# A change to a kernel

A Trainium2 kernel in raw Bass. Each change is traced through the code before it is run; then its result is given, and at the end why.

## The inputs

From the reference program:

~~~python
kernel_name = 'mk_macaron_d2_jaxref_r8_c91a48'
~~~

The reference program's inputs, by name, type and shape:

~~~text
L0_attn_x: float32 [2, 1024, 256]
L0_attn_w_qkv: float32 [6144, 256]
L0_attn_w_out: float32 [256, 2048]
L0_ffn_w_gate_up: float32 [2048, 256]
L0_ffn_w_proj: float32 [256, 1024]
L1_attn_W_Q: float32 [256, 256]
L1_attn_W_K: float32 [256, 256]
L1_attn_W_V: float32 [256, 256]
L1_ffn_gate_w: float32 [8, 256]
L1_ffn_gate_b: float32 [8]
L1_ffn_W1: float32 [8, 128, 256]
L1_ffn_W2: float32 [8, 256, 128]
L1_ffn_W3: float32 [8, 128, 256]
L1_ffn_Ws1: float32 [128, 256]
L1_ffn_Ws2: float32 [256, 128]
L1_ffn_Ws3: float32 [128, 256]
~~~

## The kernel

This version passes the check below. Parts that the changes do not touch are left out, as marked.

~~~python
import math
import numpy as np
import concourse.bass as bass
from concourse import mybir
from concourse.alu_op_type import AluOpType as ALU
B, S, D = 2, 1024, 256
P = 128
TT = S // P
DC = D // P
HALF = 512
NHALF = S // HALF
TPH = HALF // P
# ... lines 13 to 23 left out
def shape_tables():
# ... lines 25 to 40 left out
    xpos = np.stack(rows, 0).transpose(2, 0, 1, 3).astype(f).copy()
# ... lines 42 to 50 left out
    def __init__(self, sem, per_b=0, per_pair=0):
        self.sem, self.per_b, self.per_pair = sem, per_b, per_pair
# ... lines 53 to 55 left out
def build_program(nc, x, w_qkv, w_out, w_gu, w_proj, W_Q, W_K, W_V, gate_w, gate_b, W1, W2, W3, Ws1, Ws2, Ws3,
# ... lines 57 to 70 left out
    ident = sb("ident", [P, P], f32)
# ... lines 72 to 164 left out
    Pm = sb("Pm", [P, 2, S], f32)
    PT_hi = sb("PT_hi", [P, 2, TT, 2 * P], f32r)
    PT_lo = sb("PT_lo", [P, 2, TT, 2 * P], f32r)
    QK_hi = sb("QK_hi", [P, 2, 2, S], f32r)
    QK_lo = sb("QK_lo", [P, 2, 2, S], f32r)
    V_hi = sb("V_hi", [P, TT, 2 * HD], f32r)
    V_lo = sb("V_lo", [P, TT, 2 * HD], f32r)
    aT_hi = sb("aT_hi", [P, 3, DC, 2 * HD], f32r)
    aT_lo = sb("aT_lo", [P, 3, DC, 2 * HD], f32r)
    oT_hi = sb("oT_hi", [P, 2, D], f32r)
    oT_lo = sb("oT_lo", [P, 2, D], f32r)
    O_hi = sb("O_hi", [P, 2, 2 * P], f32r)
    O_lo = sb("O_lo", [P, 2, 2 * P], f32r)
    rp_a = sb("rp_a", [P, 2, HALF], f32)
    rp_q = sb("rp_q", [P, 2, HALF], f32)
    place["at"] = max(place["at"], top_stage)
    rp_s = sb("rp_s", [P, 2, HALF], f32)
    rp_b = sb("rp_b", [P, 2, HALF], f32)
    nmax = sb("nmax", [P, 16], f32)
    nbias = sb("nbias", [P, 16], f32)
    rsum = sb("rsum", [P, 16], f32)
    rinv = sb("rinv", [P, 16], f32)
    early_att = place["at"]
    a_raw = sb("a_raw", [P, 3, 2, D], f32)
    o_raw = sb("o_raw", [P, DC, 2 * HD], f32)
    rope = sb("rope", [P, 2, S], f32)
    top_att = place["at"]
    assert top_stage <= early_att
    assert max(top_setup, top_ffn, top_moe, top_ret, top_att) <= nc.sbuf_usable_end, \
        [t - nc.sbuf_usable_end for t in (top_setup, top_ffn, top_moe, top_ret, top_att)]
    def fl(ap):
        return ap.bitcast(f32)
    FFN_X = [0, TT + HEADS * TT]
    ATT_X = TT
    MOE_X = [FFN_X[1] + TT, FFN_X[1] + TT + NX * TT + TT]
    RET_X = MOE_X[0] + NX * TT
    X_ALL = MOE_X[1] + NX * TT
    LN_X = [FFN_X[0], ATT_X, FFN_X[1], MOE_X[0], RET_X, MOE_X[1]]
    NLN = len(LN_X)
    def x_final(l, t):
        if l in (4, NLN):
            return MOE_X[l // NLN] + TPH * down_no[NX - 1, t // TPH] + t % TPH + 1
        return LN_X[l] - TT + t + 1
    LN_BANKS = {(1, 1): (0, 1), (2, 0): (0, 1)}
    SLOTS = 2 * TT
    FIRST = 2
    MIDDLE = {2: ("v", 2), 3: ("qk", 1, 2), 4: ("qk", 1, 3), 5: ("qk", 1, 0), 6: ("op", 0), 7: ("op", 1), 8: ("qk", 1, 1),
              9: ("op", 2), 10: ("qk", 0, 2), 11: ("op", 3), 12: ("qk", 0, 3), 13: ("qk", 0, 0), 14: ("op", 4), 15: ("op", 5),
              16: ("qk", 0, 1), 17: ("op", 6)}
    BEHIND_PV = {3: ("wo", 0), 7: ("wT", 1), 9: ("wT", 0), 11: ("wT", 2)}
    END = {17: [("v", 0), ("op", 7)]}
    PRE = [("wT", 1), ("wT", 0), ("wT", 2), ("qk", 0, 2), ("qk", 0, 0), ("v", 0), ("qk", 0, 3), ("qk", 0, 1)]
    PRE_BANK = [0, 1, 7, 2, 3, 7, 4, 5]
    PRE_QK = [item for item in PRE if item[0] == "qk"]
# ... lines 219 to 224 stand in the diff
        return [MIDDLE[z]] if not (last and for_next(MIDDLE[z])) else []
    def behind_pv(z, last):
        return [BEHIND_PV[z]] if z in BEHIND_PV and not (last and for_next(BEHIND_PV[z])) else []
    def at_end(z, last):
        return [item for item in END.get(z, []) if not (last and for_next(item))]
    def numbered(last):
        order = [item for z in range(FIRST, SLOTS + FIRST) for item in middle(z, last) + behind_pv(z, last) + at_end(z, last)]
        kinds = [item[0] for item in order]
        return {item: (i, sum(k in ("wo", "wT", "v") for k in kinds[:i]), kinds[:i].count("op")) for i, item in enumerate(order)}
    place, place_last = numbered(False), numbered(True)
    N_SIDE, N_SIDE_LAST = len(place), len(place_last)
    N_OUT = SLOTS // 2
    N_SPLIT, N_SPLIT_LAST = (sum(i[0] in ("wo", "wT", "v") for i in p) for p in (place, place_last))
    PRE_SPLIT = 4
    from contextlib import ExitStack
    ctx = ExitStack()
    with ctx:
        def signal(name, per_b=0, per_pair=0):
            return Signal(ctx.enter_context(nc.semaphore(name)), per_b + per_pair * PAIRS, per_pair)
        two_banks = [ctx.enter_context(nc.psum_tensor(f"banks{i}", [P, 2 * HALF], f32)) for i in range(4)]
        bank = [two_banks[i // 2][:, (i % 2) * HALF:(i % 2 + 1) * HALF] for i in range(8)]
        consts_in = signal("consts_in")
        QUANT = [(0, NG_GU // 2), (NG_GU // 2, NG_GU), (NG_GU, NG)]
        w_in, w_abs, w_bf16, w_sign, quant_step = (
            [signal(f"{n}{i}") for i in range(len(QUANT))] for n in ("w_in", "w_abs", "w_bf16", "w_sign", "quant_step"))
        N_QUANT = 9
        identb_made, gw_split = signal("identb_made"), signal("gw_split")
        setup_T, setup_copied, setup_copied_v = signal("setup_T"), signal("setup_copied"), signal("setup_copied_v")
        x_in = signal("x_in", 16)
        x_out = signal("x_out", 2 * 16)
        x_added = signal("x_added", X_ALL)
        x_added.per_pair = SLOTS
        N_LN_STEPS = 6
        ln_stats, ln_step = signal("ln_stats", NLN * TT), signal("ln_step", NLN * NHALF * N_LN_STEPS)
        ln_var, ln_rstd = signal("ln_var", NLN * NHALF), signal("ln_rstd", NLN * NHALF)
        xn_ready = signal("xn_ready", NLN * TT)
        xT_psum, xT_hi_done, xT_done = (signal(n, NLN * NHALF * DC) for n in ("xT_psum", "xT_hi_done", "xT_done"))
        NS = NHALF * FT
        gate_ready, up_ready, silu_done, h_ready, h_hi_done, h_lo_done, h_sq_done = (
            signal(n, 2 * NS) for n in ("gate_ready", "up_ready", "silu_done", "h_ready", "h_hi_done", "h_lo_done", "h_sq_done"))
        sq_added, SQ_ADDS = signal("sq_added", 2 * NHALF * (FT - 1)), NHALF * (FT - 1)
        down_ready, ms_ready, inv_ready = (signal(n, 2 * TT) for n in ("down_ready", "ms_ready", "inv_ready"))
        moe_in = [signal(f"moe_in{i}", NX * 48) for i in range(2)]
        mo_wT, mo_whi = signal("mo_wT", 2 * NX * 2), signal("mo_whi", 2 * NX * 2)
        mo_wlo = signal("mo_wlo", 2 * NX * 2)
        lgT_psum, lgT_copied = signal("lgT_psum", 2 * NHALF), signal("lgT_copied", 2 * NHALF)
        mo_logits, router_step, router_exp = signal("mo_logits", 2), signal("router_step", 2 * 20), signal("router_exp", 2)
        mo_gate, mo_up, mo_silu, mo_h_ready, mo_hi_done, mo_lo_done = (
            signal(n, 2 * NX * NHALF) for n in ("mo_gate", "mo_up", "mo_silu", "mo_h_ready", "mo_hi_done", "mo_lo_done"))
# ... lines 274 to 293 left out
        s_ready, max_done, bias_done, exp_done, rinv_done = (
            signal(n, 0, SLOTS) for n in ("s_ready", "max_done", "bias_done", "exp_done", "rinv_done"))
        pT_psum, pT_hi_done, pT_lo_done = (signal(n, 0, 2 * SLOTS) for n in ("pT_psum", "pT_hi_done", "pT_lo_done"))
        pv_ready, o_hi_done, o_lo_done = (signal(n, 0, SLOTS // 2) for n in ("pv_ready", "o_hi_done", "o_lo_done"))
# ... lines 298 to 324 left out
        def _(sp):
            sp.dma_start(ident[:], t_ident).then_inc(consts_in.sem, 16)
# ... lines 327 to 399 left out
        def _(pool):
# ... lines 401 to 405 left out
            with pool.Fori(0, B) as b:
# ... lines 407 to 437 left out
                def rope_step(j0, cos_made, pair, r, k):
# ... lines 439 to 444 left out
                    part = QK_hi[:, r, k // 2, half * HALF:(half + 1) * HALF]
                    nc.gpsimd.tensor_tensor(QK_lo[:, r, k // 2, half * HALF:(half + 1) * HALF], rp_q[:, i, :], fl(part),
# ... lines 447 to 494 left out
        def _(act):
            copy = ACT.Copy
# ... lines 497 to 500 left out
            for i, (g0, g1) in enumerate(QUANT):
                raw = raw_gu[:, g0:g1, :] if i < 2 else raw_p[:]
                nc.scalar.activation(q_sign[:, g0:g1, :], raw, ACT.Sign).then_inc(w_sign[i].sem, 1)
                nc.scalar.activation(q_w[:, g0:g1, :], raw, copy).then_inc(w_bf16[i].sem, 1)
            def ln_hi(b, l, half):
                for c in range(DC):
                    act.wait_ge(xT_psum.sem, xT_psum.at(b, l * LN_GROUPS + half * DC + c + 1))
                    nc.scalar.activation(xT_hi[:, c, half * HALF:(half + 1) * HALF], bank[LN_BANKS.get((l, half), (6, 7))[c]],
                                         copy).then_inc(xT_hi_done.sem, 1)
            act.wait_ge(consts_in.sem, 64)
            nc.scalar.activation(identb[:], ident[:], copy).then_inc(identb_made.sem, 1)
            act.wait_ge(setup_T.sem, 1)
            nc.scalar.activation(gwT_hi[:].rearrange("p c e -> p (c e)"), bank[2][:, 0:DC * NE], copy).then_inc(setup_copied.sem, 1)
            ln_hi(0, 0, 0)
            for i, (c, r0) in enumerate(SETUP_GU):
                act.wait_ge(setup_T.sem, 1 + i + 1)
                nc.scalar.activation(WguT[:, c, r0 * P:(r0 + 4) * P], bank[SETUP_BANK[i % 4]].bitcast(bf16)[:, 0:HALF],
                                     copy).then_inc(setup_copied.sem, 1)
            for i in range(1, N_WP, 2):
                act.wait_ge(setup_T.sem, 1 + N_GU + i + 1)
                nc.scalar.activation(WpT[:, 2 * i:2 * i + 2, :].rearrange("p a d -> p (a d)"), bank[SETUP_BANK[i]].bitcast(bf16)[:, 0:HALF],
                                     copy).then_inc(setup_copied.sem, 1)
            with act.Fori(0, B) as b:
                def ffn(f, l):
# ... lines 525 to 530 left out
                    def hi(s):
                        act.wait_ge(h_ready.sem, h_ready.at(b, f * NS + s + 1))
                        nc.scalar.activation(hT_hi[:, s // FT, s % FT, :], ff_h[:, s % 2, :], copy).then_inc(h_hi_done.sem, 1)
                    def square(s):
                        half, ht = s // FT, s % FT
                        if ht > 2:
                            act.wait_ge(sq_added.sem, sq_added.at(b, f * SQ_ADDS + half * (FT - 1) + ht - 2))
                        to = ff_sq[:, s % 2, :] if ht else sq_sum[:, half, 0, :]
                        nc.scalar.activation(to, ff_h[:, s % 2, :], ACT.Square).then_inc(h_sq_done.sem, 1)
                    for s in range(NS):
                        silu(s)
                        if s:
                            hi(s - 1)
                            square(s - 1)
                        if s == 3:
                            ln_hi(b, l, 1)
                        if s == NS - 3:
                            ln_hi(b, l + 1, 0)
                    hi(NS - 1)
                    square(NS - 1)
                    if f == 0:
                        for i in range(PRE_EARLY):
                            first_part(i + 1, None, bank[PRE_BANK[i]], PRE[i])
                    else:
                        expert_weights_hi(0, 0)
                        expert_weights_hi(0, 1)
                def first_part(count, pair, src, item):
                    act.wait_ge(misc_ready.sem, misc_ready.at(b, count, pair))
                    if item[0] == "wo":
                        to = oT_hi[:].rearrange("p r d -> p (r d)")
                    elif item[0] == "wT":
                        to = aT_hi[:, item[1]].rearrange("p c o -> p (c o)")
                    else:
                        to = V_hi[:, 2 * item[1]:2 * item[1] + 2, :].rearrange("p t o -> p (t o)")
                    nc.scalar.activation(to, src, copy).then_inc(misc_hi.sem, 1)
                def v_hi(count, pair, i):
                    act.wait_ge(v_psum.sem, v_psum.at(b, count, pair))
                    nc.scalar.activation(V_hi[:, 2 * i:2 * i + 2, :].rearrange("p t o -> p (t o)"), bank[6],
                                         copy).then_inc(v_hi_done.sem, 1)
                def rope_shift_step(count, j0, pair, k, src):
                    i = j0 % 2
                    act.wait_ge(misc_ready.sem, misc_ready.at(b, count, pair))
                    if j0 >= 2:
                        act.wait_ge(rope_b.sem, rope_b.at(b, j0 - 1, pair))
                    nc.scalar.activation(rp_s[0:64, i, :], src[64:128, :], copy).then_inc(rope_shift.sem, 1)
                    nc.scalar.activation(rp_s[64:128, i, :], src[0:64, :], copy).then_inc(rope_shift.sem, 1)
                def rope_hi(j0, pair, r, k):
                    act.wait_ge(rope_sum.sem, rope_sum.at(b, j0 + 1, pair))
                    half = k % 2
                    nc.scalar.activation(QK_hi[:, r, k // 2, half * HALF:(half + 1) * HALF], rp_q[:, j0 % 2, :],
                                         copy).then_inc(qk_hi.sem, 1)
                def exponentials(z, n):
                    act.wait_ge(bias_done.sem, bias_done.at(b, z + 1, n))
# ... lines 584 to 595 stand in the diff
                        count = len(PRE) + work[item][0] + 1
                        if item[0] == "qk":
                            rope_shift_step(count, 4 + QK_ORDER.index(item), n, item[2], bank[7])
                        elif item[0] != "op":
                            first_part(count, n, bank[7], item)
                    waiting = None
                    for z in range(FIRST, SLOTS + FIRST):
# ... lines 603 to 609 stand in the diff
                            rope_hi(4 + QK_ORDER.index(waiting), n, waiting[1], waiting[2])
                        if z in PV_AT:
                            w = PV_AT[z]
                            act.wait_ge(pv_ready.sem, pv_ready.at(b, w + 1, n))
                            nc.scalar.activation(O_hi[:, w % 2, :], bank[6][:, 0:2 * P], copy).then_inc(o_hi_done.sem, 1)
                        if z == SLOTS + FIRST - 1 and last:
                            ln_hi(b, 2, 0)
# ... lines 617 to 623 stand in the diff
                        for item in at_end(z, last):
                            side_work(item)
                            if item == ("v", 0):
                                v_hi(3, n, 1)
                        if z == FIRST:
                            v_hi(2, n, 3)
                def attention():
                    def ahead(i):
                        item = PRE[i]
                        if item[0] == "qk":
                            rope_shift_step(i + 1, PRE_QK.index(item), None, item[2], bank[PRE_BANK[i]])
                        else:
                            first_part(i + 1, None, bank[PRE_BANK[i]], item)
                    ahead(2)
                    ahead(3)
                    ahead(4)
                    ahead(5)
                    ln_hi(b, 1, 1)
                    rope_hi(0, None, 0, PRE_QK[0][2])
                    rope_hi(1, None, 0, PRE_QK[1][2])
                    ahead(6)
                    v_hi(1, None, 1)
                    rope_hi(2, None, 0, PRE_QK[2][2])
                    ahead(7)
                    for z in range(FIRST):
                        exponentials(z, None)
                    rope_hi(3, None, 0, PRE_QK[3][2])
                    probs_hi(0, None)
                    with act.Fori(0, PAIRS - 1) as n:
                        attention_pair(n, False)
                    attention_pair(PAIRS - 1, True)
                def expert_weights_hi(m, e):
                    n = 2 * (m * NX + e)
                    act.wait_ge(mo_wT.sem, mo_wT.at(b, n + 1))
                    nc.scalar.activation(w13_hi[:, e % LAG].rearrange("p a c i -> p (a c i)"), bank[6], copy).then_inc(mo_whi.sem, 1)
                    act.wait_ge(mo_wT.sem, mo_wT.at(b, n + 2))
                    nc.scalar.activation(w2_hi[:, e % LAG, :], bank[7][:, 0:D], copy).then_inc(mo_whi.sem, 1)
                def experts(m, l):
                    def silu_hi(e, half):
                        i = up_no[e, half]
                        u = m * len(UPS) + i
                        act.wait_ge(mo_gate.sem, mo_gate.at(b, u + 1))
                        if i >= 2:
                            act.wait_ge(mo_h_ready.sem, mo_h_ready.at(b, u - 1))
                        nc.scalar.activation(mo_s[:, i % 2, :], bank[2 * (i % 2)], ACT.Silu).then_inc(mo_silu.sem, 1)
                        act.wait_ge(mo_h_ready.sem, mo_h_ready.at(b, u + 1))
                        nc.scalar.activation(mT_hi[:, e % LAG, half * HALF:(half + 1) * HALF], mo_h[:, i % 2, :],
                                             copy).then_inc(mo_hi_done.sem, 1)
                    def logits_copy(half):
                        act.wait_ge(lgT_psum.sem, lgT_psum.at(b, m * NHALF + half + 1))
                        nc.scalar.activation(lgT[:, half * HALF:(half + 1) * HALF], bank[4 + half][0:NE, :], copy).then_inc(lgT_copied.sem, 1)
# ... lines 675 to 695 left out
                def retention_weights_hi(part):
                    act.wait_ge(ret_in.sem, ret_in.at(b, 16 * 3))
                    nc.scalar.activation(r_hi[:, part].rearrange("p c o -> p (c o)"), r_raw[:, part].rearrange("p c o -> p (c o)"),
                                         copy).then_inc(r_hi_done.sem, 1)
                def retention_weights_rotated(part):
                    act.wait_ge(r_lo_done.sem, r_lo_done.at(b, 2))
                    of, to = ((r_hi, r_rot_hi), (r_lo, r_rot_lo))[part]
                    for m in range(2):
                        src = fl(of[:, m]).rearrange("p c (i two) -> p c i two", two=2)
                        dst = to[:, m].rearrange("p c (i two) -> p c i two", two=2)
                        nc.scalar.activation(dst[:, :, :, 0], src[:, :, :, 1], copy, scale=-1.0).then_inc(r_rot_done.sem, 1)
                        nc.scalar.activation(dst[:, :, :, 1], src[:, :, :, 0], copy).then_inc(r_rot_done.sem, 1)
                def retention(l):
                    def q_hi(k):
                        m, oc, half = RET_QK[k]
                        act.wait_ge(r_sum.sem, r_sum.at(b, k + 1))
                        nc.scalar.activation(rq_hi[:, m, oc, half * HALF:(half + 1) * HALF], ra_[:, k % 2, :], copy).then_inc(r_qhi.sem, 1)
                    def v_hi(t):
                        act.wait_ge(r_v_ready.sem, r_v_ready.at(b, t + 1))
                        nc.scalar.activation(rv_hi[:, t, :], bank[4 + t % 4][:, 0:D], copy).then_inc(r_vhi.sem, 1)
# ... lines 716 to 726 left out
                    for i, (nh, mt, c0) in enumerate(RET_STEPS):
# ... lines 728 to 730 left out
                        nc.scalar.activation(at_hi[:, mt, c0:], ra_[:, i % 2, c0:], copy).then_inc(r_athi.sem, 1)
# ... lines 732 to 741 left out
        def _(dve):
# ... lines 743 to 778 left out
            def part(i, n, q):
# ... lines 780 to 784 left out
            for i in range(len(QUANT)):
                dve.wait_ge(w_abs[i].sem, 1)
                nc.vector.tensor_reduce(part(i, 0, q_sum), part(i, 0, q_abs), AX, ALU.add).then_inc(quant_step[i].sem, 1)
            for i in range(len(QUANT)):
                nc.vector.tensor_scalar(part(i, 0, q_scale), part(i, 1, q_sum), 1.0 / GROUP, None, ALU.mult).then_inc(quant_step[i].sem, 1)
            for i in range(len(QUANT)):
                nc.vector.tensor_scalar(part(i, 0, q_scale2), part(i, 2, q_scale), 1e-8, None, ALU.max).then_inc(quant_step[i].sem, 1)
            for i in range(len(QUANT)):
                nc.vector.tensor_scalar(part(i, 0, q_thr), part(i, 3, q_scale2), 0.5 + 1 / 512, None, ALU.mult).then_inc(quant_step[i].sem, 1)
# ... lines 794 to 797 left out
            def mask(i):
                nc.vector.tensor_tensor(part(i, 0, q_mask), part(i, 0, q_abs), over_groups(part(i, 4, q_thr)),
                                        ALU.is_gt).then_inc(quant_step[i].sem, 1)
            def size(i):
                nc.vector.tensor_tensor(part(i, 0, q_size), part(i, 5, q_mask), over_groups(part(i, 0, q_scale2)),
                                        ALU.mult).then_inc(quant_step[i].sem, 1)
            def signed(i):
                dve.wait_ge(w_sign[i].sem, 1)
                nc.vector.tensor_tensor(part(i, 0, q_what), part(i, 6, q_size), part(i, 0, q_sign), ALU.mult).then_inc(quant_step[i].sem, 1)
            def difference(i):
                dve.wait_ge(w_bf16[i].sem, 1)
                nc.vector.tensor_tensor(part(i, 0, q_diff), part(i, 7, q_what), part(i, 0, q_w), ALU.subtract).then_inc(quant_step[i].sem, 1)
            def straight_through(i):
                nc.vector.tensor_tensor(part(i, 0, q_out), part(i, 0, q_w), part(i, 8, q_diff), ALU.add).then_inc(quant_step[i].sem, 1)
# ... lines 812 to 832 left out
            with dve.Fori(0, B) as b:
# ... lines 834 to 879 left out
                                expert_weights_lo(0, 1)
                    ln_variance(b, l, 1)
                    for s in range(NS):
                        product(s)
                        if s:
                            lo(s - 1)
                        if s == 0:
                            ln_normalise(b, l, 1)
                        if s == 3:
                            ln_lo(b, l, 1)
                        if s == FT + 1:
                            down(0)
                            ln_variance(b, l + 1, 0)
                        if s == FT + 2:
                            ln_normalise(b, l + 1, 0)
                        if s == NS - 3:
                            ln_lo(b, l + 1, 0)
                    lo(NS - 1)
                    if f == 0:
                        for i in range(PRE_EARLY):
                            second_part(i + 1, None, bank[PRE_BANK[i]], PRE[i])
                    else:
                        expert_weights_lo(0, 0)
                    down(1)
                def second_part(made, pair, src, item):
                    dve.wait_ge(misc_hi.sem, misc_hi.at(b, made, pair))
                    if item[0] == "wo":
                        to, of = (x[:].rearrange("p r d -> p (r d)") for x in (oT_lo, oT_hi))
                    elif item[0] == "wT":
                        to, of = (x[:, item[1]].rearrange("p c o -> p (c o)") for x in (aT_lo, aT_hi))
                    else:
                        to, of = (x[:, 2 * item[1]:2 * item[1] + 2, :].rearrange("p t o -> p (t o)") for x in (V_lo, V_hi))
                    nc.vector.tensor_tensor(to, src, fl(of), ALU.subtract).then_inc(misc_read.sem, 1)
                def v_lo(count, pair, i):
                    dve.wait_ge(v_hi_done.sem, v_hi_done.at(b, count, pair))
                    to, of = (x[:, 2 * i:2 * i + 2, :].rearrange("p t o -> p (t o)") for x in (V_lo, V_hi))
                    nc.vector.tensor_tensor(to, bank[6], fl(of), ALU.subtract).then_inc(v_lo_done.sem, 1)
                def rope_cos(j0, pair, k, src):
                    half = k % 2
                    dve.wait_ge(rope_shift.sem, rope_shift.at(b, 2 * (j0 + 1), pair))
                    nc.vector.tensor_tensor(rp_a[:, j0 % 2, :], src, rope[:, 0, half * HALF:(half + 1) * HALF],
                                            ALU.mult).then_inc(misc_read.sem, 1)
                def maximum(z, n):
                    q = z % SLOTS
                    dve.wait_ge(s_ready.sem, s_ready.at(b, z + 1, n))
                    nc.vector.tensor_reduce(nmax[:, q:q + 1], two_banks[z % 2][:], AX, ALU.max,
                                            negate=True).then_inc(max_done.sem, 1)
                    dve.wait_ge(max_done.sem, max_done.at(b, z + 1, n))
                    nc.vector.tensor_scalar(nbias[:, q:q + 1], nmax[:, q:q + 1], SM_SCALE, None, ALU.mult).then_inc(bias_done.sem, 1)
                def sum_inverse(z, n):
# ... lines 930 to 940 stand in the diff
                    for j in range(2):
                        q = 2 * w + j
                        t = q % TT
                        nc.vector.scalar_tensor_tensor(X[:, t, :], bank[7][:, j * D:(j + 1) * D], rinv[:, q:q + 1],
                                                       X[:, t, :], ALU.mult, ALU.add).then_inc(x_added.sem, 1)
                        if last and q >= TT:
                            ln_statistics(b, 2, t)
                def attention_pair(n, last):
                    work = place_last if last else place
                    def side_work(item):
                        if item[0] == "qk":
                            rope_cos(4 + QK_ORDER.index(item), n, item[2], bank[7])
                        elif item[0] == "op":
                            add_head(item[1], len(PRE) + work[item][0] + 1, n, last)
                        else:
                            second_part(PRE_SPLIT + work[item][1] + 1, n, bank[7], item)
                    for z in range(FIRST, SLOTS + FIRST):
                        if z < SLOTS or not last:
                            maximum(z, n)
                        if z - 1 < SLOTS or not last:
                            sum_inverse(z - 1, n)
                        for item in middle(z, last):
                            side_work(item)
                        if z in PV_AT:
                            w = PV_AT[z]
                            dve.wait_ge(o_hi_done.sem, o_hi_done.at(b, w + 1, n))
                            nc.vector.tensor_tensor(O_lo[:, w % 2, :], bank[6][:, 0:2 * P], fl(O_hi[:, w % 2, :]),
                                                    ALU.subtract).then_inc(o_lo_done.sem, 1)
                        if z == SLOTS + FIRST - 1 and last:
                            ln_lo(b, 2, 0)
# ... lines 971 to 977 stand in the diff
                            ln_normalise(b, 2, 0)
                        for item in at_end(z, last):
                            side_work(item)
                            if item == ("v", 0):
                                v_lo(3, n, 1)
                        if z == FIRST:
                            v_lo(2, n, 3)
                def attention():
                    def ahead(i):
                        item = PRE[i]
                        if item[0] == "qk":
                            rope_cos(PRE_QK.index(item), None, item[2], bank[PRE_BANK[i]])
                        else:
                            second_part(1 + sum(before[0] != "qk" for before in PRE[:i]), None, bank[PRE_BANK[i]], item)
                    def rope_add(j):
                        dve.wait_ge(misc_read.sem, misc_read.at(b, PRE.index(PRE_QK[j]) + 1))
                        dve.wait_ge(rope_b.sem, rope_b.at(b, j + 1))
                        if j >= 2:
                            dve.wait_ge(qk_lo.sem, qk_lo.at(b, j - 1))
                        nc.vector.tensor_tensor(rp_q[:, j % 2, :], rp_a[:, j % 2, :], rp_b[:, j % 2, :], ALU.add).then_inc(rope_sum.sem, 1)
                    def rope_lo(j):
                        _, r, k = PRE_QK[j]
                        part = (slice(None), r, k // 2, slice(k % 2 * HALF, (k % 2 + 1) * HALF))
                        dve.wait_ge(qk_hi.sem, qk_hi.at(b, j + 1))
                        nc.vector.tensor_tensor(QK_lo[part], rp_q[:, j % 2, :], fl(QK_hi[part]), ALU.subtract).then_inc(qk_lo.sem, 1)
                    ln_variance(b, 1, 1)
                    ahead(2)
                    ln_normalise(b, 1, 1)
                    ahead(3)
                    ahead(4)
                    ln_lo(b, 1, 1)
                    rope_add(0)
                    rope_add(1)
                    ahead(5)
                    rope_lo(0)
                    rope_lo(1)
                    ahead(6)
                    rope_add(2)
                    rope_lo(2)
                    v_lo(1, None, 1)
                    ahead(7)
                    for z in range(FIRST):
                        maximum(z, None)
                    rope_add(3)
                    rope_lo(3)
                    sum_inverse(0, None)
                    probs_lo(0, None)
                    with dve.Fori(0, PAIRS - 1) as n:
                        attention_pair(n, False)
                    attention_pair(PAIRS - 1, True)
# ... lines 1028 to 1125 left out
                def retention_weights_lo(part):
                    dve.wait_ge(r_hi_done.sem, r_hi_done.at(b, part + 1))
                    nc.vector.tensor_tensor(r_lo[:, part].rearrange("p c o -> p (c o)"), r_raw[:, part].rearrange("p c o -> p (c o)"),
                                            fl(r_hi[:, part].rearrange("p c o -> p (c o)")), ALU.subtract).then_inc(r_lo_done.sem, 1)
# ... lines 1130 to 1208 left out
        def _(pe):
# ... lines 1210 to 1214 left out
            def transpose_x(b, l, half):
                for c in range(DC):
                    for j in range(TPH):
# ... lines 1218 to 1220 left out
                        last = nc.tensor.transpose(bank[LN_BANKS.get((l, half), (6, 7))[c]][:, j * P:(j + 1) * P],
                                                   XN[:, t, c * P:(c + 1) * P], ident[:])
                    last.then_inc(xT_psum.sem, 1)
            pe.wait_ge(consts_in.sem, 64)
            for c in range(DC):
                last = nc.tensor.transpose(bank[2][:, c * NE:(c + 1) * NE], gw_raw[:, c * P:(c + 1) * P], ident[0:NE, 0:NE])
# ... lines 1227 to 1246 left out
            with pe.Fori(0, B) as b:
# ... lines 1248 to 1302 left out
                        for i in range(PRE_EARLY):
                            weights(PRE[i][1], bank[PRE_BANK[i]])
                    else:
                        x_ready(l + 1, 0)
                        expert_weights(0, 0)
                    down(1)
                def weights(m, to):
                    for c in range(DC):
                        for r in range(2):
                            last = nc.tensor.transpose(to[:, (c * 2 + r) * P:(c * 2 + r + 1) * P],
                                                       a_raw[:, m, r, c * P:(c + 1) * P], ident[:])
                    last.then_inc(misc_ready.sem, 1)
                def out_weights():
                    for r in range(2):
                        for c in range(DC):
                            last = nc.tensor.transpose(bank[7][:, r * D + c * P:r * D + (c + 1) * P],
                                                       o_raw[:, c, r * HD:(r + 1) * HD], ident[:])
                    last.then_inc(misc_ready.sem, 1)
                def project(r, k, to):
                    m, half = k // 2, k % 2
                    cols, head = slice(half * HALF, (half + 1) * HALF), slice(r * HD, (r + 1) * HD)
                    for c in range(DC):
                        last = split3(to, aT_hi[:, m, c, head], aT_lo[:, m, c, head], xT_hi[:, c, cols], xT_lo[:, c, cols],
                                      c == 0, c == DC - 1)
                    last.then_inc(misc_ready.sem, 1)
                def values(i, to, ready):
                    for t in (2 * i, 2 * i + 1):
                        rows = slice(t * P, (t + 1) * P)
                        for c in range(DC):
                            last = split3(to[:, t % 2 * 2 * HD:(t % 2 + 1) * 2 * HD], xT_hi[:, c, rows], xT_lo[:, c, rows],
                                          aT_hi[:, 2, c, :], aT_lo[:, 2, c, :], c == 0, c == DC - 1)
                    last.then_inc(ready.sem, 1)
                def out_project(w):
                    r = w // (TT // 2)
                    for j in range(2):
                        q = slice(j * P, (j + 1) * P)
                        last = split3(bank[7][:, j * D:(j + 1) * D], O_hi[:, w % 2, q], O_lo[:, w % 2, q], oT_hi[:, r, :], oT_lo[:, r, :],
                                      True, True)
                    last.then_inc(misc_ready.sem, 1)
                QK_READY = {0: 3, TPH: 4, TT: 7, TT + TPH: 8, SLOTS: 8 + 3}
                def scores_of(z, n):
                    r, q = z % SLOTS // TT, slice(z % TT * P, (z % TT + 1) * P)
                    if z in QK_READY:
                        pe.wait_ge(qk_lo.sem, qk_lo.at(b, QK_READY[z], n))
                    if z >= 2:
                        pe.wait_ge(exp_done.sem, exp_done.at(b, z - 1, n))
                    for half in range(NHALF):
                        if z < FIRST and n is None and half == 0:
                            continue
                        cols = slice(half * HALF, (half + 1) * HALF)
# ... lines 1353 to 1368 stand in the diff
                    def side_work(item):
                        at, _, outs = work[item]
                        pe.wait_ge(misc_read.sem, misc_read.at(b, len(PRE) + at - outs, n))
                        pe.wait_ge(x_added.sem, x_added.at(b, ATT_X + 2 * outs, n))
                        if item[0] == "wo":
                            pe.wait_ge(o_in.sem, o_in.at(b, 16, n))
                            out_weights()
                        elif item[0] == "wT":
                            pe.wait_ge(a_in.sem, a_in.at(b, 2 * 48, n))
                            weights(item[1], bank[7])
                        elif item[0] == "qk":
                            project(item[1], item[2], bank[7])
                        elif item[0] == "v":
                            values(item[1], bank[7], misc_ready)
                        else:
                            pe.wait_ge(o_lo_done.sem, o_lo_done.at(b, item[1] + 1, n))
                            out_project(item[1])
                    def times_v(w):
                        hw = slice(w // (TT // 2) * HD, (w // (TT // 2) + 1) * HD)
                        if w:
                            pe.wait_ge(o_lo_done.sem, o_lo_done.at(b, w, n))
                        else:
                            pe.wait_ge(v_lo_done.sem, v_lo_done.at(b, 2, n))
                            pe.wait_ge(misc_read.sem, misc_read.at(b, len(PRE) + 1, n))
                        for kt in range(TT):
                            if kt % 4 == 0:
                                pe.wait_ge(pT_lo_done.sem, pT_lo_done.at(b, 4 * w + 3 + kt // 4, n))
                            done = split3(bank[6][:, 0:2 * P], V_hi[:, kt, hw], V_lo[:, kt, hw], PT_hi[:, w % 2, kt, :], PT_lo[:, w % 2, kt, :],
                                          kt == 0, kt == TT - 1)
                        done.then_inc(pv_ready.sem, 1)
                    for z in range(FIRST, SLOTS + FIRST):
                        if z < SLOTS or not last:
                            scores_of(z, n)
                        for item in middle(z, last):
                            side_work(item)
                        if z in PV_AT:
                            times_v(PV_AT[z])
                        if z == SLOTS + FIRST - 1 and last:
                            transpose_x(b, 2, 0)
# ... lines 1408 to 1414 stand in the diff
                                pe.wait_ge(o_lo_done.sem, o_lo_done.at(b, SLOTS // 2, n))
                                values(1, bank[6], v_psum)
                        if z == FIRST:
                            pe.wait_ge(v_lo_done.sem, v_lo_done.at(b, 1, n))
                            values(3, bank[6], v_psum)
                def attention(l):
                    x_ready(l, 0)
                    for i, item in enumerate(PRE):
                        if i < PRE_EARLY:
                            continue
                        if 3 <= i <= 4:
                            pe.wait_ge(x_added.sem, x_added.at(b, ATT_X + i - 4))
                        if 3 <= i <= 5:
                            pe.wait_ge(misc_read.sem, misc_read.at(b, i - 2))
                        if item[0] == "wT":
                            weights(item[1], bank[PRE_BANK[i]])
                        elif item[0] == "qk":
                            project(item[1], item[2], bank[PRE_BANK[i]])
                        else:
                            values(item[1], bank[PRE_BANK[i]], misc_ready)
                        if i == 5:
                            pe.wait_ge(misc_read.sem, misc_read.at(b, PRE_EARLY))
                            transpose_x(b, l, 1)
                            values(1, bank[6], v_psum)
                            x_ready(l, 1)
                    pe.wait_ge(qk_lo.sem, qk_lo.at(b, 2))
                    for z in range(FIRST):
                        q, cols = slice(z * P, (z + 1) * P), slice(0, HALF)
                        split3(two_banks[z][:, cols], QK_hi[:, 0, 0, q], QK_lo[:, 0, 0, q], QK_hi[:, 0, 1, cols], QK_lo[:, 0, 1, cols], True, True)
                    for z in range(FIRST):
                        scores_of(z, None)
                    transpose_probs(0, None)
                    with pe.Fori(0, PAIRS - 1) as n:
                        attention_pair(n, False)
                    attention_pair(PAIRS - 1, True)
                def expert_weights(m, e):
                    n = m * NX + e
                    pe.wait_ge(moe_in[n % 2].sem, moe_in[n % 2].at(b, 48 * (n // 2 + 1)))
                    if e:
                        pe.wait_ge(mo_wlo.sem, mo_wlo.at(b, 2 * n))
                    for a in range(2):
                        for c in range(DC):
                            last = nc.tensor.transpose(bank[6][:, (a * DC + c) * EI:(a * DC + c + 1) * EI],
                                                       moe_raw[:, n % 2, a, c * P:(c + 1) * P], ident[:])
                    last.then_inc(mo_wT.sem, 1)
                    for c in range(DC):
                        last = nc.tensor.transpose(bank[7][:, c * P:(c + 1) * P], moe_raw[:, n % 2, 2, c * EI:(c + 1) * EI], ident[:])
                    last.then_inc(mo_wT.sem, 1)
                def experts(m, l):
                    def up(e, half):
# ... lines 1465 to 1482 left out
                    def down(e, half):
                        n = 2 * down_no[e, half]
                        pe.wait_ge(mo_lo_done.sem, mo_lo_done.at(b, m * len(UPS) + up_no[e, half] + 1))
                        for i in range(2):
                            if n:
                                pe.wait_ge(x_added.sem, x_added.at(b, MOE_X[m] + 2 * (n + i - 1)))
                            elif i == 0:
# ... lines 1490 to 1505 left out
                    def logits_back():
                        for t in range(TT):
                            last = nc.tensor.transpose(bank[4][:, t * NE:(t + 1) * NE], lgT[:, t * P:(t + 1) * P], ident[0:NE, 0:NE])
# ... lines 1509 to 1529 left out
                def retention(l):
# ... lines 1531 to 1561 left out
                    def mix(t):
# ... lines 1563 to 1565 left out
                        elif t < TPH + 2:
# ... lines 1567 to 1626 left out
~~~

## The check

Each version is built for the chip and then run in the instruction-level simulator with its race detector on. The run must end, and the outputs must be finite and agree with the reference within bounds. A version can fail by a data race, a semaphore race, a deadlock, NaN or inf, wrong values, a read of memory that it has not written, or a refusal by the build. The simulator fills memory that was never written with NaN and refuses most reads of bytes that still belong to an earlier tile.

## Change 1, to the kernel above

~~~diff
--- before.py
+++ after.py
@@ -219,6 +219,8 @@
     PRE_EARLY = 2
     QK_ORDER = [("qk", 1, k) for k in (2, 3, 0, 1)] + [("qk", 0, k) for k in (2, 3, 0, 1)]
     PV_AT = {3 + 2 * w: w for w in range(SLOTS // 2)}
+    def probs_bank(z, last):
+        return 2 if last and z == SLOTS - 1 else 4
     def for_next(item):
         return item[0] == "wT" or item[:2] in (("qk", 0), ("v", 0))
     def middle(z, last):
@@ -584,12 +586,12 @@
                     q = z % SLOTS
                     nc.scalar.activation(Pm[:, z % 2, :], two_banks[z % 2][:], ACT.Exp, bias=nbias[:, q:q + 1],
                                          scale=SM_SCALE, accum_out=rsum[:, q:q + 1]).then_inc(exp_done.sem, 1)
-                def probs_hi(z, n):
+                def probs_hi(z, n, last=False):
                     w = z // 2
                     for g in range(2):
                         act.wait_ge(pT_psum.sem, pT_psum.at(b, 2 * z + g + 1, n))
                         nc.scalar.activation(PT_hi[:, w % 2, 4 * g:4 * g + 4, z % 2 * P:(z % 2 + 1) * P],
-                                             bank[4 + g].rearrange("p (k q) -> p k q", k=4), copy).then_inc(pT_hi_done.sem, 1)
+                                             bank[probs_bank(z, last) + g].rearrange("p (k q) -> p k q", k=4), copy).then_inc(pT_hi_done.sem, 1)
                 def attention_pair(n, last):
                     work = place_last if last else place
                     def side_work(item):
@@ -603,7 +605,7 @@
                         for item in middle(z, last):
                             side_work(item)
                         if z % 2 == 0 and z - 1 < SLOTS:
-                            probs_hi(z - 1, n)
+                            probs_hi(z - 1, n, last)
                         if z < SLOTS or not last:
                             exponentials(z, n)
                         if waiting and waiting[2] < 2:
@@ -617,7 +619,7 @@
                         for item in behind_pv(z, last):
                             side_work(item)
                         if z % 2 and (z - 1 < SLOTS or not last):
-                            probs_hi(z - 1, n)
+                            probs_hi(z - 1, n, last)
                         if waiting and waiting[2] >= 2:
                             rope_hi(4 + QK_ORDER.index(waiting), n, waiting[1], waiting[2])
                         waiting = MIDDLE[z] if MIDDLE[z][0] == "qk" and MIDDLE[z] in work else None
@@ -930,11 +932,11 @@
                     q = z % SLOTS
                     dve.wait_ge(exp_done.sem, exp_done.at(b, z + 1, n))
                     nc.vector.reciprocal(rinv[:, q:q + 1], rsum[:, q:q + 1]).then_inc(rinv_done.sem, 1)
-                def probs_lo(z, n):
+                def probs_lo(z, n, last=False):
                     for g in range(2):
                         dve.wait_ge(pT_hi_done.sem, pT_hi_done.at(b, 2 * z + g + 1, n))
                         part = (slice(None), z // 2 % 2, slice(4 * g, 4 * g + 4), slice(z % 2 * P, (z % 2 + 1) * P))
-                        nc.vector.tensor_tensor(PT_lo[part], bank[4 + g].rearrange("p (k q) -> p k q", k=4),
+                        nc.vector.tensor_tensor(PT_lo[part], bank[probs_bank(z, last) + g].rearrange("p (k q) -> p k q", k=4),
                                                 fl(PT_hi[part]), ALU.subtract).then_inc(pT_lo_done.sem, 1)
                 def add_head(w, ready, n, last):
                     dve.wait_ge(misc_ready.sem, misc_ready.at(b, ready, n))
@@ -971,7 +973,7 @@
                         for item in behind_pv(z, last):
                             side_work(item)
                         if z - 1 < SLOTS or not last:
-                            probs_lo(z - 1, n)
+                            probs_lo(z - 1, n, last)
                         if z == SLOTS - 1 and last:
                             ln_variance(b, 2, 0)
                         if z == SLOTS and last:
@@ -1353,16 +1355,16 @@
                         last = split3(two_banks[z % 2][:, cols], QK_hi[:, r, 0, q], QK_lo[:, r, 0, q],
                                       QK_hi[:, r, 1, cols], QK_lo[:, r, 1, cols], True, True)
                     last.then_inc(s_ready.sem, 1)
-                def transpose_probs(z, n):
+                def transpose_probs(z, n, last=False):
                     pe.wait_ge(exp_done.sem, exp_done.at(b, z + 1, n))
                     for g in range(2):
                         if z == 0:
                             pe.wait_ge(misc_read.sem, misc_read.at(b, len(PRE)))
-                        else:
+                        elif probs_bank(z, last) == 4:
                             pe.wait_ge(pT_lo_done.sem, pT_lo_done.at(b, 2 * (z - 1) + g + 1, n))
                         for k in range(4):
                             kt = 4 * g + k
-                            last = nc.tensor.transpose(bank[4 + g][:, k * P:(k + 1) * P], Pm[:, z % 2, kt * P:(kt + 1) * P], ident[:])
+                            last = nc.tensor.transpose(bank[probs_bank(z, last) + g][:, k * P:(k + 1) * P], Pm[:, z % 2, kt * P:(kt + 1) * P], ident[:])
                         last.then_inc(pT_psum.sem, 1)
                 def attention_pair(n, last):
                     work = place_last if last else place
@@ -1408,7 +1410,7 @@
                         for item in behind_pv(z, last):
                             side_work(item)
                         if z - 1 < SLOTS or not last:
-                            transpose_probs(z - 1, n)
+                            transpose_probs(z - 1, n, last)
                         for item in at_end(z, last):
                             side_work(item)
                             if item == ("v", 0):
~~~

### Trace

1. The hunks, in the diff's order.
 - `probs_bank(z, last)` is new: 2 when `last and z == SLOTS - 1`, else 4. `SLOTS = 2 * TT = 16`, so it concerns slot 15.
 - ScalarE `probs_hi` gains `last`. It reads `bank[probs_bank(z, last) + g]` and writes `PT_hi`.
 - The two ScalarE calls of `probs_hi` pass `last`.
 - VectorE `probs_lo` gains `last`, reads the chosen bank and writes `PT_lo`. Its call passes `last`.
 - TensorE `transpose_probs` gains `last`. It writes the chosen bank, and the `pT_lo_done` wait now depends on `probs_bank(z, last) == 4`. Its call passes `last`.

2. Intended case: last pair, z = 15. Banks 2 and 3 are `two_banks[1]`, which held the scores of slot 15. Are those scores still being read when the transposes land? `pe.wait_ge(exp_done.sem, exp_done.at(b, z + 1, n))` waits for exp(15), which reads that buffer. `exponentials` itself waits `bias_done`, which follows `maximum(15)`. Both readers are therefore finished. `scores_of(17)` would write these banks, but `if z < SLOTS or not last` skips it. Both readers compute bank 2 + g from the real boolean. No overwrite occurs here.

3. Last pair, the dropped wait. `pT_lo_done` for slot 14 protected banks 4 and 5, which slot 15 does not write in this pair. `PT_hi` and `PT_lo` for w = 7 use index 1, columns 128..255 for z = 15. Their previous reader is `times_v(5)`, issued on TensorE before these transposes, and the Trainium skill's TensorE page says that MATMULs start and complete in program order. `times_v(7)` at z = 17 waits `pT_lo_done` up to 4·7+3+1 = 32, which covers both groups of slot 15. This place closes.

4. Does every tracing-time evaluation of `probs_bank` in `transpose_probs` see the boolean? The parameter is named `last`, and the inner loop contains `last = nc.tensor.transpose(bank[probs_bank(z, last) + g][:, k * P:(k + 1) * P], ...)`. The right side is evaluated first, then the name is rebound to the returned instruction. The next k therefore passes an instruction object as `last`. The old function had no such parameter, so the rebinding was harmless there.

5. What does that object do in `last and z == SLOTS - 1`? It carries `then_inc`, and nothing printed gives it a false truth value; an ordinary Python object is true. For z other than 15 the second operand is False, so bank 4 is returned whatever `last` is. Slots 0..14 and 16, 17 are unaffected. In the last pair `last` is already True, so slot 15 is unaffected too.

6. The pairs inside `with pe.Fori(0, PAIRS - 1) as n: attention_pair(n, False)`. At z = 16 the call is `transpose_probs(15, n, False)`.
 - g = 0: the test sees False, so bank 4, and the wait is `pT_lo_done` at 2·14+0+1 = 29. k = 0 writes bank 4 columns 0..127. Then `last` is an instruction, so k = 1, 2, 3 write bank 2 columns 128..511. `last.then_inc(pT_psum.sem, 1)` follows.
 - g = 1: `probs_bank(15, last)` is 2, so the `elif` is not taken and there is no wait. k = 0..3 all write bank 3, and `pT_psum` is incremented again.

7. Who reads, and from where? ScalarE at z = 16 calls `probs_hi(15, n, False)`: a genuine False, so banks 4 and 5. No rebinding occurs in that function, nor in `probs_lo`. After `pT_psum` reaches 31 it copies bank 4: one 128-column block of slot 15 and three blocks left by slot 14. After 32 it copies bank 5, which holds slot 14 entirely. VectorE then subtracts the same banks. So `PT_hi` and `PT_lo` for slot 15 carry key tiles 1..7 of slot 14's probabilities.

8. Does anything repair this before use? `times_v(7)` multiplies `V` with `PT_hi[:, 1, kt, :]`, whose second half is slot 15. `add_head` scales with `rinv[:, q:q + 1]`, here from the row sums of slot 15, and adds to `X[:, 7, :]`. The row tile thus receives attention weights of the 128 preceding queries with foreign normalisers. The values are finite: stale bank contents are genuine exponentials. The misplaced blocks in banks 2 and 3 are never read.

9. Do the stray writes or the missing wait also break order? Banks 2 and 3 were released by exp(15), and `scores_of(17)` rewrites them later on TensorE; `maximum(17)` waits `s_ready`. Bank 5 is subtler: the absent wait was 2·14+2 = 30, so ScalarE's read of bank 5 for slot 15 is no longer formally behind VectorE's `probs_lo(14)` read of bank 5. Value 29 on g = 0 orders only the first half. The Trainium skill's PSUM page says that ScalarE and VectorE reads of one bank at the same time collide as well.

10. Can that overlap arise in practice? VectorE issues the g = 1 subtraction next after g = 0. TensorE needs the increment to 29 and then makes eight transposes, while ScalarE first copies bank 4 before touching bank 5. The VectorE read would normally be over. Both accesses are reads, so no bytes are in dispute; a collision is possible only as a matter of timing.

11. Counts. `pT_psum`, `pT_hi_done` and `pT_lo_done` still rise by two per slot, and the next pair's transposes wait values 31 and 32 as before. No hang follows, and no threshold is met by a different increment.

12. The number of pairs is in left-out lines; the code loops over `PAIRS - 1` of them, so any looped pair meets the fault once per batch element, deterministically. Weighing: the last pair traces clean, the unordered ScalarE and VectorE reads of bank 5 are a lesser possibility, and the wrong bank in the looped pairs is certain on every schedule. A finite but wrong attention result for row tile 7 of the second head in each looped pair is forecast, well beyond the precision that the three-product splits aim at.

Verdict before the run: it gives wrong values (chance of passing: 5 in 100).

### Result

The version failed with a data race.

~~~text
PsumBankConflict: PSUM bank conflict (core 0): Activation READ(banks2) and the earlier DVE READ(banks2) both use PSUM bank 5, partitions 0-31, and nothing orders them: the earlier instruction is DVE instruction #272 and engine Activation is only synchronized with DVE instructions through #271.
Prior Instruction I-4816 : DVE TensorTensor wait:S[pT_hi_done]>=R[DVE_tmp_4813] out=[dt.float32r@PT_lo_137_set+3072:[[4096, 128], [256, 4], [1, 128]]] in=[dt.float32@banks2_set+512:[[1024, 128], [1, 512]], dt.float32@PT_hi_136_set+3072:[[4096, 128], [256, 4], [1, 128]]] op=AluOpType.subtract  update:S[pT_lo_done]++1
Current Instruction I-1947 : ACT Activation wait:S[pT_psum]>=R[Activation_tmp_1944] out=[dt.float32r@PT_hi_136_set+3200:[[4096, 128], [256, 4], [1, 128]]] in=[dt.float32@banks2_set+512:[[1024, 128], [1, 512]], 0, 1, 0] func=ActivationFunctionType.Copy  update:S[pT_hi_done]++1
~~~

## Trying a fix

Steps 4, 6 and 9 found it. `PT_hi`+3200 is ScalarE's slot 15, g = 1; `PT_lo`+3072 is VectorE's #272, slot 14, g = 1; `banks2_set`+512 is bank 5. The rebound `last` removed the wait for 30. Renaming the transpose result keeps the bank choice and wait consistent.

~~~diff
--- before.py
+++ after.py
@@ -1365,6 +1365,6 @@
                         for k in range(4):
                             kt = 4 * g + k
-                            last = nc.tensor.transpose(bank[probs_bank(z, last) + g][:, k * P:(k + 1) * P], Pm[:, z % 2, kt * P:(kt + 1) * P], ident[:])
-                        last.then_inc(pT_psum.sem, 1)
+                            done = nc.tensor.transpose(bank[probs_bank(z, last) + g][:, k * P:(k + 1) * P], Pm[:, z % 2, kt * P:(kt + 1) * P], ident[:])
+                        done.then_inc(pT_psum.sem, 1)
                 def attention_pair(n, last):
                     work = place_last if last else place
~~~

Looped pairs return to banks 4 and 5 with waits 29 and 30. In the last pair slot 15 uses banks 2 and 3 after `exp_done`, and counts stay the same. The new risk is the next writer of banks 2 and 3, in left-out lines; it likely waits for `ln_lo(b, 2, 0)`, issued on VectorE after `probs_lo(15)`. That makes a second fault unlikely. Chance of passing: 88 in 100.

The patched version passed the check.

The pass confirms that the rename closes the race and that the outputs agree with the reference; the patched version was not run on a chip. It cures the fault and gives up nothing: slot 15 of the last pair keeps banks 2 and 3 without the `pT_lo_done` wait. The forecast's next writer, said to wait likely for `ln_lo(b, 2, 0)`, was a guess at left-out lines; the pass does not show which wait protects it.

## Why change 1 failed

The case turns on bank × quadrant: the Trainium skill's PSUM page counts ScalarE and VectorE reads there as a collision if they overlap. Before the change the TensorE wait for `pT_lo_done` at 30 preceded the increment of `pT_psum` to 32, which ScalarE awaits, and so ordered the two reads. In the looped pairs the rebound `last` made slot 15 skip that wait at g = 1.

A chip would be harmed: in each looped pair the code sends seven of slot 15's eight blocks to banks 2 and 3 while their readers use banks 4 and 5, so wrong values follow on any timing (not run).

The trace in hindsight. Step 9 found the pair that the message reports, and step 10 then set it aside: "Both accesses are reads, so no bytes are in dispute; a collision is possible only as a matter of timing." That assumed that probable timing satisfies the check, and that two reads cannot spoil each other; on trn2, reads that do collide in one bank × quadrant mostly return wrong data. The message asks whether anything orders the two. Step 12 repeated the error in "a lesser possibility".

The missing order was as certain as the wrong bank, and it is met at the copy of bank 5, before any output can be compared, so the data race comes first.

Steps 4 to 8 hold against the code; their wrong values were not run to. In the patched version the looped pairs wait for 30 and write banks 4 and 5, and the last pair uses banks 2 and 3 for slot 15.

To carry over. When a change adds a parameter that selects a PSUM bank or a wait, check whether the body rebinds that name. If a wait falls away, treat two engines' unordered accesses to one bank × quadrant as a race, reads included, however far apart they are likely to run.
